# A change to a kernel

A Trainium2 kernel in Tile for eight cores. Each change is traced through the code before it is run; then its result is given, and at the end why.

## The inputs

From the reference program:

~~~python
kernel_name = 'mk_audio_tower_d1_tok_audfeat2048_r4_778e33'
~~~

The reference program's inputs, by name, type and shape, before any split over the cores:

~~~text
x: bfloat16 [64, 125, 64]
L0_tok_W: bfloat16 [1024, 512]
L0_tok_b: bfloat16 [512]
L0_tok_g1: bfloat16 [1024]
L0_tok_b1: bfloat16 [1024]
L0_tok_g2: bfloat16 [512]
L0_tok_b2: bfloat16 [512]
L0_attn_w_gate: bfloat16 [2816, 512]
L0_attn_g_gate: bfloat16 [512]
L0_attn_w_down: bfloat16 [512, 1408]
L0_attn_g_down: bfloat16 [1408]
L0_ffn_router_w: bfloat16 [32, 512]
L0_ffn_w_gate: bfloat16 [32, 512, 192]
L0_ffn_w_up: bfloat16 [32, 512, 192]
L0_ffn_w_down: bfloat16 [32, 192, 512]
~~~

## The kernel

This version passes the check below. Lines that stand in the diff are not repeated here, as marked.

~~~python
import concourse.bass as bass
from concourse import mybir
from concourse.kernels.custom_comms.mesh import (
    tile_mesh_allgather_device,
    tile_mesh_alltoall_device,
    tile_mesh_reducescatter_device,
)
G = [list(range(8))]
A = mybir.AluOpType
AF = mybir.ActivationFunctionType
X = mybir.AxisListType.X
BF = mybir.dt.bfloat16
F16 = mybir.dt.float16
F32 = mybir.dt.float32
E = mybir.EngineType
MAGIC = 12582912.0
OFF = 1536.0
ALL = ("core_a", "core_b", "hbm")
def input_shard_spec():
    return {
        "x": (ALL, None, None),
        "L0_attn_w_down": (ALL, None),
        "L0_attn_g_down": (ALL,),
        "L0_ffn_w_gate": (ALL, None, None),
        "L0_ffn_w_up": (ALL, None, None),
        "L0_ffn_w_down": (ALL, None, None),
    }
def kernel(tc, ins, outs):
    nc = tc.nc
    out = outs[0]
    pid = nc.sync.partition_id()
    T = 56
    with (
        tc.sbuf_pool(name="sb", bufs=1) as sb,
        tc.sbuf_pool(name="wk", bufs=2) as wk,
        tc.psum_pool(name="ps", bufs=2) as pp,
        tc.manual_schedule(engines={E.PE, E.Activation, E.DVE, E.SP}),
    ):
        def ps(shape, dt, tag):
            return pp.tile(shape, dt, name="ps" + tag, tag=tag)
        idf = sb.tile([128, 128], F32, name="idf")
        nc.gpsimd.memset(idf[:], 0.0)
        nc.gpsimd.affine_select(
# ... lines 44 to 64 stand in the diff
            for j in range(2):
                nc.sync.dma_start(
                    out=wg[:, h * 2 + j, :],
                    in_=wgs[bass.ds(pid * 176 + (h * 1408 + j * 88), 88), :],
                )
        mg = sb.tile([128, 4, 4, 192], BF, name="mg")
        mu = sb.tile([128, 4, 4, 192], BF, name="mu")
        md = sb.tile([128, 6, 512], BF, name="md")
        def load_expert(w, n, e, after=None):
            i = nc.sync.dma_start(out=w[:, e], in_=ins[n][e].rearrange("(p k) i -> p k i", k=4))
            if after is not None:
                wait_for(i, after)
        def wait_for(i, after):
            tc.add_manual_dep(i.ins, after.ins.name, mybir.DependencyInfo(mybir.DependencyClass.Sync, mybir.DependencyReason.DATA), reason="dma order")
# ... lines 79 to 91 stand in the diff
                                pattern=[[-4, 8]], channel_multiplier=1)
        nc.gpsimd.affine_select(out=own[:], in_=own[:], compare_op=A.is_ge, fill=0.0, base=3,
                                pattern=[[4, 8]], channel_multiplier=-1)
        lm = sb.tile([32, 8, 4], F32, name="lm")
# ... lines 96 to 103 stand in the diff
        nc.vector.memset(e6[:], 1e-6)
        e5 = sb.tile([128, 1], F32, name="e5")
        nc.vector.memset(e5[:], 1e-5)
        e11 = sb.tile([128, 1], F32, name="e11")
        nc.vector.memset(e11[:], 1e-11)
        poff = sb.tile([128, 1], F32, name="poff")
        nc.vector.memset(poff[:], OFF)
        moff = sb.tile([128, 1], F32, name="moff")
        nc.vector.memset(moff[:], -OFF)
        oneb = sb.tile([128, 1], BF, name="oneb")
        nc.vector.memset(oneb[:], 1.0)
        wnum = sb.tile([128, 2], F32, name="wnum")
        nc.vector.memset(wnum[:, 0:1], 1.0 / (2816 * 512))
        nc.vector.memset(wnum[:, 1:2], 1.0 / (512 * 1408))
        idh = sb.tile([128, 128], F16, name="idh")
        xq = sb.tile([128, 4 * T + 2], BF, name="xq")
# ... lines 120 to 131 stand in the diff
        nc.scalar.activation(out=m3[:, 0:1], in_=ms[:, 1:2], func=AF.Ln, bias=e6[0:T])
        nc.scalar.activation(out=m3[:, 0:1], in_=m3[:, 0:1], func=AF.Exp, scale=0.5)
        gbf = sb.tile([128, 2, 8], F32, name="gbf")
        nc.vector.tensor_copy(out=gbf[:], in_=gb1[:])
        hi = sb.tile([128, 8, 58], BF, name="hi")
        lo = sb.tile([128, 8, T], BF, name="lo")
        xg = sb.tile([128, 8, T], F32, name="xg")
        nc.vector.tensor_copy(out=hi[:, :, 56:58], in_=gb1[:].rearrange("p a k -> p k a"))
        for i in range(2):
            s4 = slice(4 * i, 4 * i + 4)
            nc.vector.tensor_tensor(out=xg[:, s4], in0=xps[:, s4], in1=gbf[:, 0, s4].unsqueeze(2).to_broadcast([128, 4, T]), op=A.mult)
            nc.vector.tensor_copy(out=hi[:, s4, 0:T], in_=xg[:, s4])
            nc.vector.tensor_tensor(out=lo[:, s4], in0=xg[:, s4], in1=hi[:, s4, 0:T], op=A.subtract)
        dg1 = sb.tile([T, 3, T], F32, name="dg1")
        nc.vector.tensor_scalar(out=m3[:, 1:2], in0=ms[:, 1:2], scalar1=1e-6, scalar2=1e-6, op0=A.add, op1=A.mult)
# ... lines 147 to 164 stand in the diff
                    nc.tensor.matmul(yp[:, k, :], w_, hi[:, kk, :], start=(kk == 0 and k == 0), stop=False)
                    nc.tensor.matmul(yp[:, k, 0:T], w_, lo[:, kk, :], start=False, stop=False)
                else:
                    nc.tensor.matmul(yp[:, k, 0:T], w_, lo[:, kk, :], start=False, stop=False)
                    nc.tensor.matmul(yp[:, k, :], w_, hi[:, kk, :], start=False, stop=(k == 3))
        def bc4(ap):
            return ap.unsqueeze(1).to_broadcast([128, 4, T])
        def bct(ap):
            return ap.unsqueeze(2).to_broadcast([128, 4, T])
        def mean4(src, tag):
            m_ = ps([128, T], F32, tag)
            for k in range(4):
                nc.tensor.matmul(m_[:], onm[:], src[:, k, :], start=(k == 0), stop=(k == 3))
# ... lines 178 to 215 stand in the diff
        q2 = sb.tile([128, 4, T], BF, name="q2")
        nc.scalar.activation(out=q2[:], in_=c2[:], func=AF.Square)
        c2b = sb.tile([128, 4, T], BF, name="c2b")
        nc.vector.tensor_copy(out=c2b[:], in_=c2[:])
        Ap = ps([128, T], F32, "D")
        for k in range(4):
            nc.tensor.matmul(Ap[:], G2[:, k, :], c2b[:, k, :], start=(k == 0), stop=(k == 3))
        vt2 = ps([T, 1], F32, "A")
# ... lines 224 to 238 stand in the diff
        nc.scalar.activation(out=r2[:], in_=r2[:], func=AF.Exp, scale=-0.5)
# ... lines 240 to 271 stand in the diff
        nc.gpsimd.tensor_tensor(out=h[:], in0=cg[:], in1=bc4(r2[:]), op=A.mult)
        nc.gpsimd.tensor_tensor(out=h[:], in0=h[:], in1=bct(b2f), op=A.add)
        mx = sb.tile([128, T], F32, name="mx")
        nc.vector.tensor_reduce(out=mx[:], in_=u3[:].rearrange("p k t -> p t k"), op=A.max, axis=X, apply_absolute_value=True)
        vv = sb.tile([T, 1], F32, name="vv")
        nc.vector.scalar_tensor_tensor(out=vv[:], in0=D2[:], scalar=r2t[:], in1=DBs[:], op0=A.mult, op1=A.add)
        nc.vector.scalar_tensor_tensor(out=vv[:], in0=vv[:], scalar=r2t[:], in1=B2[0:T], op0=A.mult, op1=A.add)
        nc.scalar.activation(out=vv[:], in_=vv[:], func=AF.Ln, scale=1.0 + 1e-6, bias=e11[0:T])
        sd3 = sb.tile([T, 1], F32, name="sd3")
        nc.scalar.activation(out=sd3[:], in_=vv[:], func=AF.Exp, scale=0.5)
        rr = sb.tile([T, 1], F32, name="rr")
        nc.scalar.activation(out=rr[:], in_=vv[:], func=AF.Exp, scale=-0.5)
        mt = ps([T, 128], F32, "C")
# ... lines 285 to 290 stand in the diff
        dg = sb.tile([T, T], F32, name="dg")
        nc.vector.tensor_scalar(out=dg[:], in0=idf[0:T, 0:T], scalar1=iv[:], scalar2=127.0, op0=A.mult, op1=A.mult)
        sc = ps([128, T], F32, "D")
        nc.tensor.matmul(sc[:], onf[0:T, :], dg[:], start=True, stop=True)
        al = sb.tile([T, 1], F32, name="al")
# ... lines 296 to 301 stand in the diff
        tile_mesh_allgather_device(tc, xqa[:], xq[:], "R p f -> S p R f", replica_groups=G)
        nc.scalar.preload_act_table_set("silu_and_others")
        rwt = sb.tile([128, 4, 32], BF, name="rwt")
        p_ = ps([128, 4, 32], BF, "C")
# ... lines 306 to 326 stand in the diff
            for a in range(4):
# ... lines 328 to 336 stand in the diff
        for j in range(11):
            nc.tensor.transpose(p_[:, j, :], dq[:, j * 128:(j + 1) * 128], idh[0:64, 0:64])
# ... lines 339 to 348 stand in the diff
        wdf = wda[:].rearrange("p j r o -> p j (r o)")
        alx = sb.tile([T, 2, 4, 8, 14], BF, name="alx")
        for i in range(2):
            (nc.vector, nc.gpsimd)[i].tensor_tensor(
                out=alx[:, i], in0=idb[0:T, 0:T].rearrange("p (t l) -> p t l", t=4).unsqueeze(2).to_broadcast([T, 4, 8, 14]),
                in1=xqa[0:T, :, 224 + i].unsqueeze(1).unsqueeze(3).to_broadcast([T, 4, 8, 14]), op=A.mult)
        alp = ps([112, 4], F32, "C")
# ... lines 356 to 361 stand in the diff
                nc.tensor.matmul(gp[:], xr[:, k, t].rearrange("p r l -> p (r l)"),
                                 wgt[:, k].rearrange("p a o -> p (a o)"), start=(k == 0), stop=(k == 3))
            if t == 0:
                for t_ in range(4):
                    for i in range(2):
# ... lines 367 to 382 stand in the diff
        sq2 = sb.tile([T, 1], F32, name="sq2")
        rs2 = sb.tile([T, 1], F32, name="rs2")
        nc.scalar.preload_act_table_set("natural_log_exp_and_others")
        ssr = nc.vector.tensor_reduce(out=ss2[:], in_=st[:, :, 1], op=A.add, axis=X)
        load_expert(mg, "L0_ffn_w_gate", 3, ssr)
        load_expert(mu, "L0_ffn_w_up", 3)
        nc.sync.dma_start(
            out=md[:], in_=ins["L0_ffn_w_down"].rearrange("e i h -> (e i) h").rearrange("(t p) h -> p t h", p=128)
        )
        nc.scalar.activation(out=ss2[:], in_=ss2[:], func=AF.Ln, scale=1.0 / 1408, bias=e6[0:T])
        nc.scalar.activation(out=sq2[:], in_=ss2[:], func=AF.Exp, scale=0.5)
        nc.vector.tensor_reduce(out=am2[:], in_=st[:, :, 0], op=A.max, axis=X)
        nc.vector.scalar_tensor_tensor(out=am2[:], in0=sq2[:], scalar=1e-5, in1=am2[:], op0=A.mult, op1=A.max)
        nc.scalar.activation(out=rs2[:], in_=ss2[:], func=AF.Exp, scale=-0.5)
        iv2 = sb.tile([T, 1], F32, name="iv2")
# ... lines 398 to 404 stand in the diff
        qt_ = ps([128, 11, T], F16, "A")
        for j in range(11):
            nc.tensor.transpose(qt_[:, j, :], uq[:, j * 128:(j + 1) * 128], idh[0:T, 0:T])
        qT = sb.tile([128, 11, T], BF, name="qT")
        nc.scalar.activation(out=qT[:, 0:5], in_=qt_[:, 0:5], func=AF.Identity, bias=moff[:])
        nc.vector.tensor_scalar(out=qT[:, 5:11], in0=qt_[:, 5:11], scalar1=OFF, scalar2=None, op0=A.subtract)
        bt = ps([128, T], F32, "C")
        nc.tensor.matmul(bt[:], onf[0:T, :], dg2[:], start=True, stop=True)
        bts = sb.tile([128, T], F32, name="bts")
        nc.scalar.copy(out=bts[:], in_=bt[:])
        mgs = sb.tile([128, 2, 4, 128], BF, name="mgs")
        mus = sb.tile([128, 2, 4, 128], BF, name="mus")
        for w, ws in ((mg, mgs), (mu, mus)):
            for i in range(2):
                nc.gpsimd.tensor_copy(out=ws[:, i, :, 0:64], in_=w[:, 2 * i, :, 128:192])
                nc.gpsimd.tensor_copy(out=ws[:, i, :, 64:128], in_=w[:, 2 * i + 1, :, 0:64])
        zp = ps([128, 4, T], F32, "B")
        for k in range(4):
            for j in range(11):
                nc.tensor.matmul(zp[:, k, :], wdf[:, j, k::4], qT[:, j, :], start=(j == 0), stop=(j == 10))
        zs = sb.tile([128, 4, T], F32, name="zs")
        nc.vector.tensor_tensor(out=zs[:], in0=zp[:], in1=bc4(bts[:]), op=A.mult)
        h2 = sb.tile([128, 4, T], BF, name="h2")
        nc.vector.tensor_tensor(out=h2[:], in0=zs[:], in1=h[:], op=A.add)
        m_ = mean4(h2, "C")
        c4 = sb.tile([128, 4, T], BF, name="c4")
        nc.vector.tensor_tensor(out=c4[:], in0=h2[:], in1=bc4(m_[:]), op=A.subtract)
        xa = sb.tile([128, 8, 4, T], BF, name="xa")
        tile_mesh_allgather_device(
            tc, xa[:].rearrange("p r k t -> p r (k t)"), c4[:].rearrange("p k t -> p (k t)"),
            "R p f -> S p R f", replica_groups=G)
        lg = ps([T, 32], F32, "C")
        for k in range(4):
            nc.tensor.matmul(lg[:], c4[:, k, :], rwt[:, k, :], start=(k == 0), stop=(k == 3))
        q4 = sb.tile([128, 4, T], BF, name="q4")
        nc.scalar.activation(out=q4[:], in_=c4[:], func=AF.Square)
        vt4 = ps([T, 1], F32, "D")
        for k in range(4):
            nc.tensor.matmul(vt4[:], q4[:, k, :], onm[:, 0:1], start=(k == 0), stop=(k == 3))
        ls_ = sb.tile([T, 32], F32, name="ls_")
        nc.vector.tensor_copy(out=ls_[:], in_=lg[:])
        m8 = sb.tile([T, 8], F32, name="m8")
        nc.vector.max(out=m8[:], in_=ls_[:])
        rp = sb.tile([T, 32], F32, name="rp")
        nc.vector.match_replace(out=rp[:], in_to_replace=m8[:], in_values=ls_[:], imm_value=-1e30)
        r4 = sb.tile([T, 1], F32, name="r4")
        nc.scalar.activation(out=r4[:], in_=vt4[:], func=AF.Ln, bias=e5[0:T])
        nc.scalar.activation(out=r4[:], in_=r4[:], func=AF.Exp, scale=-0.5)
        nm = sb.tile([T, 1], F32, name="nm")
        nc.vector.tensor_scalar(out=nm[:], in0=m8[:, 0:1], scalar1=r4[:], scalar2=-1.0, op0=A.mult, op1=A.mult)
        ex = sb.tile([T, 32], F32, name="ex")
        nc.scalar.activation(out=ex[:], in_=ls_[:], func=AF.Exp, scale=r4[:], bias=nm[:])
        nc.scalar.preload_act_table_set("silu_and_others")
        sm = sb.tile([T, 1], F32, name="sm")
        we = sb.tile([T, 32], F32, name="we")
        wb = sb.tile([T, 33], BF, name="wb")
        nc.vector.tensor_copy(out=wb[:, 32:33], in_=r4[:])
        nc.vector.scalar_tensor_tensor(out=we[:], in0=rp[:], scalar=-1e29, in1=ex[:], op0=A.is_lt, op1=A.mult, accum_out=sm[:])
        nc.vector.reciprocal(out=sm[:], in_=sm[:])
        nc.vector.tensor_scalar(out=wb[:, 0:32], in0=we[:], scalar1=sm[:], scalar2=r4[:], op0=A.mult, op1=A.mult)
        wtp = ps([33, T], BF, "D")
        nc.tensor.transpose(wtp[:], wb[:], idb[0:T, 0:T])
        wt = sb.tile([33, T], BF, name="wt")
        nc.vector.tensor_copy(out=wt[:], in_=wtp[:])
        wa = sb.tile([33, 8, T], BF, name="wa")
        tile_mesh_allgather_device(tc, wa[:], wt[:], "R p f -> S p R f", replica_groups=G)
        def ecols(w, ws, t, k):
            if t % 3 == 0:
                return w[:, 2 * (t // 3), k, 0:128]
            if t % 3 == 2:
                return w[:, 2 * (t // 3) + 1, k, 64:192]
            return ws[:, t // 3, k, :]
        PARTS = ((0, 40), (40, 16))
# ... lines 478 to 487 stand in the diff
                nc.tensor.matmul(up[:], ecols(mu, mus, t, k), xa[:, :, k, lo_:lo_ + n], start=(k == 0), stop=(k == 3))
            live[p, t] = (gp, up)
        def weights(t):
# ... lines 491 to 516 stand in the diff
            rpt[p] = sb.tile([128, 8, 4 * n], BF, name=f"rpt{p}")
            for k in range(4):
                dp = ps([128, 8 * n], F32, "D")
                for t in range(6):
                    nc.tensor.matmul(dp[:], md[:, t, k::4], hT[p][:, t, :], start=(t == 0), stop=(t == 5))
                dst = acc[p][:, :, k, :]
                src = dp[:].rearrange("p (r t) -> p r t", r=8)
                if k % 2:
                    nc.vector.tensor_copy(out=dst, in_=src)
                else:
                    nc.scalar.copy(out=dst, in_=src)
            tile_mesh_alltoall_device(tc, rpt[p][:], acc[p][:].rearrange("p r k t -> p r (k t)"), replica_groups=G)
        fa = {}
        for p, (lo_, n) in enumerate(PARTS):
            fp = ps([n, 512], F32, "AB"[p])
            for k in range(4):
                nc.tensor.matmul(fp[:, k::4], h2[:, k, lo_:lo_ + n], idb[:], start=(k == 0), stop=False)
            rs = sb.tile([128, 4 * n], BF, name=f"rs{p}")
            with nc.allow_low_precision("sum of eight in fp32, stored bf16"):
                nc.vector.tensor_reduce(out=rs[:], in_=rpt[p][:].rearrange("p r f -> p f r"), op=A.add, axis=X)
            for k in range(4):
                nc.tensor.matmul(fp[:, k::4], rs[:, k * n:(k + 1) * n], idb[:], start=False, stop=(k == 3))
            ft = sb.tile([n, 512], BF, name=f"ft{p}")
            nc.vector.tensor_copy(out=ft[:, 0:256], in_=fp[:, 0:256])
            nc.scalar.copy(out=ft[:, 256:512], in_=fp[:, 256:512])
            fa[p] = sb.tile([n, 8, 512], BF, name=f"fa{p}")
            tile_mesh_allgather_device(tc, fa[p][:], ft[:], "R p f -> S p R f", replica_groups=G)
            nc.sync.dma_start(
                out=out.rearrange("b s h -> (b s) h").rearrange("(r l) h -> l r h", r=8)[lo_:lo_ + n], in_=fa[p][:])
~~~

## The check

Each version is built for the chip and then run in the instruction-level simulator with its race detector on. The run must end, and the outputs must be finite and agree with the reference within bounds. A version can fail by a data race, a semaphore race, a deadlock, NaN or inf, wrong values, a read of memory that it has not written, or a refusal by the build. The simulator fills memory that was never written with NaN and refuses most reads of bytes that still belong to an earlier tile. Tile gives a tile its slot at its first write; tiles of one tag take their slots in the order in which the code first writes them, while other ready work may be reordered; a deadlock over slots is found when the kernel is built. The race detector takes semaphore waits and drains, with what follows from them, as order. Queue order serves between TensorE's matmuls and transposes, except in the row-tile case below; on another engine it does not order a compute instruction's write after an earlier compute instruction's read, whatever the distance. It also counts as data races, when nothing orders them, two engines on one PSUM bank and 32-partition quadrant, reads included; two matmuls from different row tiles of one tiling mode into one bank and quadrant; and two Pool instructions in which different Q7 cores both read or both write the same 16 partitions, the cores being counted from each operand's start partition. A wait on an engine's compute instruction covers its earlier compute instructions. Most reads of SBUF or PSUM bytes last written under another tensor's name are refused, padding included.

## Change 1, to the kernel above

~~~diff
--- before.py
+++ after.py
@@ -44,21 +44,31 @@
             out=idf[:], in_=idf[:], compare_op=A.not_equal, fill=1.0, base=0,
             pattern=[[-1, 128]], channel_multiplier=1,
         )
+        nc.scalar.preload_act_table_set("natural_log_exp_and_others")
+        onm = sb.tile([128, 128], BF, name="onm")
+        nc.vector.memset(onm[:], 1.0 / 512)
+        wz = sb.tile([128, 512], BF, name="wz")
+        nc.vector.memset(wz[:], 0.0)
+        def warm(n):
+            w_ = ps([128, 512], F32, "D")
+            for _ in range(n):
+                nc.tensor.matmul(w_[:], onm[:], wz[:], start=True, stop=True)
         xt = sb.tile([T, 1024], BF, name="xt")
         nc.sync.dma_start(
             out=xt[:, :],
             in_=ins["x"][:, 0:112, :].rearrange("b (q t) f -> b q (t f)", q=7),
         )
         gb1 = sb.tile([128, 2, 8], BF, name="gb1")
-        nc.scalar.dma_start(out=gb1[:, 0, :], in_=ins["L0_tok_g1"].rearrange("(p k) -> p k", k=8))
-        nc.scalar.dma_start(out=gb1[:, 1, :], in_=ins["L0_tok_b1"].rearrange("(p k) -> p k", k=8))
+        nc.sync.dma_start(out=gb1[:, 0, :], in_=ins["L0_tok_g1"].rearrange("(p k) -> p k", k=8))
         W = sb.tile([128, 8, 512], BF, name="W")
         Wv = ins["L0_tok_W"].rearrange("(p k) n -> p k n", k=8)
         for i in range(4):
-            (nc.scalar, nc.sync)[i % 2].dma_start(out=W[:, 2 * i:2 * i + 2], in_=Wv[:, 2 * i:2 * i + 2])
+            nc.sync.dma_start(out=W[:, 2 * i:2 * i + 2], in_=Wv[:, 2 * i:2 * i + 2])
+            if i == 0:
+                nc.sync.dma_start(out=gb1[:, 1, :], in_=ins["L0_tok_b1"].rearrange("(p k) -> p k", k=8))
         v2 = sb.tile([128, 4, 4], BF, name="v2")
         wd = sb.tile([64, 1408], BF, name="wd")
-        nc.scalar.dma_start(out=wd[:], in_=ins["L0_attn_w_down"][:, :])
+        nc.sync.dma_start(out=wd[:], in_=ins["L0_attn_w_down"][:, :])
         wg = sb.tile([88, 4, 512], BF, name="wg")
         wgs = ins["L0_attn_w_gate"]
         for h in range(2):
@@ -79,13 +89,18 @@
         for e in range(2):
             load_expert(mg, "L0_ffn_w_gate", e)
             load_expert(mu, "L0_ffn_w_up", e)
-        nc.scalar.preload_act_table_set("natural_log_exp_and_others")
         for i, nme in enumerate(("L0_tok_b", "L0_tok_g2", "L0_tok_b2", "L0_attn_g_gate")):
             nc.gpsimd.dma_start(out=v2[:, i, :], in_=ins[nme].rearrange("(p k) -> p k", k=4))
         rw = sb.tile([32, 512], BF, name="rw")
         nc.gpsimd.dma_start(out=rw[:], in_=ins["L0_ffn_router_w"][:, :])
         gdn = sb.tile([112, 176], BF, name="gdn")
         nc.gpsimd.dma_start(out=gdn[:], in_=ins["L0_attn_g_down"].rearrange("(a n) -> a n", a=1).to_broadcast([112, 176]))
+        v2f = sb.tile([128, 4, 4], F32, name="v2f")
+        nc.gpsimd.tensor_copy(out=v2f[:], in_=v2[:])
+        bb, g2f, b2f, ggf = (v2f[:, i, :] for i in range(4))
+        G2 = sb.tile([128, 4, 128], BF, name="G2")
+        nc.gpsimd.tensor_tensor(out=G2[:], in0=onm[:].unsqueeze(1).to_broadcast([128, 4, 128]),
+                                in1=g2f.unsqueeze(2).to_broadcast([128, 4, 128]), op=A.mult)
         own = sb.tile([32, 8], F32, name="own")
         nc.gpsimd.memset(own[:], 1.0)
         nc.gpsimd.affine_select(out=own[:], in_=own[:], compare_op=A.is_ge, fill=0.0, base=0,
@@ -96,8 +111,9 @@
         nc.gpsimd.memset(lm[:], 0.0)
         nc.gpsimd.affine_select(out=lm[:], in_=lm[:], compare_op=A.not_equal, fill=1.0, base=0,
                                 pattern=[[-4, 8], [-1, 4]], channel_multiplier=1)
-        onm = sb.tile([128, 128], BF, name="onm")
-        nc.vector.memset(onm[:], 1.0 / 512)
+        sel = sb.tile([33, 7, 128], BF, name="sel")
+        nc.gpsimd.memset(sel[:], 0.0)
+        nc.gpsimd.memset(sel[32:33, 6, :], 1.0)
         onf = sb.tile([128, 128], F32, name="onf")
         nc.vector.memset(onf[:], 1.0)
         e6 = sb.tile([128, 1], F32, name="e6")
@@ -120,12 +136,15 @@
         nc.vector.memset(xq[:, 224:226], 0.0)
         idb = sb.tile([128, 128], BF, name="idb")
         nc.vector.tensor_copy(out=idb[:], in_=idf[:])
+        nc.vector.tensor_copy(out=idh[:], in_=idf[:])
         bs = sb.tile([T, 2, 6], F32, name="bs")
         for i in range(2):
             nc.vector.bn_stats(out=bs[:, i, :], in_=xt[:, i * 512:(i + 1) * 512])
+        warm(5)
         xps = ps([128, 8, T], BF, "A")
         for k in range(8):
             nc.tensor.transpose(xps[:, k, :], xt[:, k::8], idb[0:T, 0:T])
+        warm(3)
         ms = sb.tile([T, 2], F32, name="ms")
         nc.vector.bn_aggr(out=ms[:], in_=bs[:].rearrange("p a b -> p (a b)"))
         m3 = sb.tile([T, 2], F32, name="m3")
@@ -147,18 +166,13 @@
         nc.vector.tensor_scalar(out=dg1[:, 0, :], in0=idf[0:T, 0:T], scalar1=ms[:, 0:1], scalar2=-1.0, op0=A.mult, op1=A.mult)
         nc.vector.tensor_scalar(out=dg1[:, 1, :], in0=idf[0:T, 0:T], scalar1=m3[:, 0:1], scalar2=None, op0=A.mult)
         nc.vector.tensor_scalar(out=dg1[:, 2, :], in0=idf[0:T, 0:T], scalar1=m3[:, 1:2], scalar2=None, op0=A.mult)
-        bp = ps([128, 3, T], F32, "C")
-        nc.tensor.matmul(bp[:], onf[0:T, :], dg1[:], start=True, stop=True)
-        bcs = sb.tile([128, 3, T], F32, name="bcs")
-        nc.scalar.copy(out=bcs[:], in_=bp[:])
-        v2f = sb.tile([128, 4, 4], F32, name="v2f")
-        nc.vector.tensor_copy(out=v2f[:], in_=v2[:])
-        bb, g2f, b2f, ggf = (v2f[:, i, :] for i in range(4))
-        G2 = sb.tile([128, 4, 128], BF, name="G2")
-        nc.gpsimd.tensor_tensor(out=G2[:], in0=onm[:].unsqueeze(1).to_broadcast([128, 4, 128]),
-                                in1=g2f.unsqueeze(2).to_broadcast([128, 4, 128]), op=A.mult)
         yp = ps([128, 4, 58], F32, "B")
         for kk in range(8):
+            if kk == 6:
+                bp = ps([128, 3, T], F32, "C")
+                nc.tensor.matmul(bp[:], onf[0:T, :], dg1[:], start=True, stop=True)
+                bcs = sb.tile([128, 3, T], F32, name="bcs")
+                nc.scalar.copy(out=bcs[:], in_=bp[:])
             for k in range(4):
                 w_ = W[:, kk, k::4]
                 if kk < 7:
@@ -178,38 +192,32 @@
             return m_
         bm = ps([128, 4], F32, "C")
         nc.tensor.matmul(bm[:], onf[:], b2f, start=True, stop=True)
-        ls = sb.tile([32, 4], F32, name="ls")
-        nc.vector.tensor_reduce(out=ls[:], in_=lm[:].rearrange("p c l -> p l c"), op=A.add, axis=X)
-        sel = sb.tile([33, 7, 128], BF, name="sel")
-        nc.vector.tensor_scalar(out=ls[:], in0=ls[:], scalar1=own[:, bass.ds(nc.vector.partition_id(), 1)], scalar2=None, op0=A.mult)
-        nc.gpsimd.memset(sel[:], 0.0)
-        nc.gpsimd.memset(sel[32:33, 6, :], 1.0)
-        nc.gpsimd.tensor_copy(out=sel[0:32, 0:6].rearrange("p a b -> p (a b)").rearrange("p (l i) -> p l i", l=4),
-                              in_=ls[:].unsqueeze(2).to_broadcast([32, 4, 192]))
         awd = sb.tile([64, 1408], BF, name="awd")
         nc.vector.tensor_scalar(out=awd[:].bitcast(mybir.dt.uint16), in0=wd[:].bitcast(mybir.dt.uint16), scalar1=0x7FFF, scalar2=None, op0=A.bitwise_and)
         cd = sb.tile([128, 4, 2], F32, name="cd")
         nc.vector.tensor_copy(out=cd[:], in_=yp[:, :, 56:58])
-        nc.vector.tensor_tensor(out=cd[:, :, 1], in0=cd[:, :, 1], in1=bb, op=A.add)
+        nc.gpsimd.tensor_tensor(out=cd[:, :, 1], in0=cd[:, :, 1], in1=bb, op=A.add)
+        pd = sb.tile([128, 4, T], F32, name="pd")
+        nc.gpsimd.tensor_tensor(out=pd[:], in0=bc4(bcs[:, 1, :]), in1=bct(cd[:, :, 1]), op=A.mult)
         y = sb.tile([128, 4, T], F32, name="y")
-        for k in range(4):
-            nc.vector.scalar_tensor_tensor(out=y[:, k, :], in0=bcs[:, 0, :], scalar=cd[:, k, 0:1], in1=yp[:, k, 0:T], op0=A.mult, op1=A.add)
-        for k in range(4):
-            nc.vector.scalar_tensor_tensor(out=y[:, k, :], in0=bcs[:, 1, :], scalar=cd[:, k, 1:2], in1=y[:, k, :], op0=A.mult, op1=A.add)
+        nc.vector.tensor_tensor(out=y[:], in0=bc4(bcs[:, 0, :]), in1=bct(cd[:, :, 0]), op=A.mult)
+        nc.vector.tensor_tensor(out=y[:], in0=yp[:, :, 0:T], in1=y[:], op=A.add)
+        nc.vector.tensor_tensor(out=y[:], in0=y[:], in1=pd[:], op=A.add)
         yb = sb.tile([128, 4, T], BF, name="yb")
         nc.vector.tensor_copy(out=yb[:], in_=y[:])
         awg = sb.tile([88, 4, 512], BF, name="awg")
-        nc.vector.tensor_scalar(out=awg[:].bitcast(mybir.dt.uint16), in0=wg[:].bitcast(mybir.dt.uint16), scalar1=0x7FFF, scalar2=None, op0=A.bitwise_and)
+        U16 = mybir.dt.uint16
+        nc.vector.tensor_scalar(out=awg[:, 0:2].bitcast(U16), in0=wg[:, 0:2].bitcast(U16), scalar1=0x7FFF, scalar2=None, op0=A.bitwise_and)
+        j4 = sb.tile([128, 4], F32, name="j4")
         bmean = sb.tile([128, 1], F32, name="bmean")
-        nc.vector.tensor_reduce(out=bmean[:], in_=bm[:], op=A.add, axis=X)
-        nc.vector.tensor_scalar(out=bmean[:], in0=bmean[:], scalar1=1.0 / 512, scalar2=None, op0=A.mult)
+        nc.scalar.activation(out=j4[:], in_=bm[:], func=AF.Identity, scale=1.0 / 512, accum_out=bmean[:])
         b2c = sb.tile([128, 2, 4], F32, name="b2c")
-        nc.vector.tensor_scalar(out=b2c[:, 0, :], in0=b2f, scalar1=bmean[:], scalar2=None, op0=A.subtract)
-        nc.vector.tensor_tensor(out=b2c[:, 1, :], in0=b2c[:, 0, :], in1=b2c[:, 0, :], op=A.mult)
+        nc.gpsimd.tensor_scalar(out=b2c[:, 0, :], in0=b2f, scalar1=bmean[:], scalar2=None, op0=A.subtract)
+        nc.gpsimd.tensor_tensor(out=b2c[:, 1, :], in0=b2c[:, 0, :], in1=b2c[:, 0, :], op=A.mult)
         bgg = sb.tile([128, 4], F32, name="bgg")
-        nc.vector.tensor_tensor(out=bgg[:], in0=b2c[:, 0, :], in1=ggf, op=A.mult)
+        nc.gpsimd.tensor_tensor(out=bgg[:], in0=b2c[:, 0, :], in1=ggf, op=A.mult)
         b2s = sb.tile([128, 4], F32, name="b2s")
-        nc.vector.tensor_scalar(out=b2s[:], in0=b2c[:, 0, :], scalar1=2.0 / 512, scalar2=None, op0=A.mult)
+        nc.gpsimd.tensor_scalar(out=b2s[:], in0=b2c[:, 0, :], scalar1=2.0 / 512, scalar2=0.0, op0=A.mult, op1=A.add)
         m_ = mean4(yb, "C")
         c2 = sb.tile([128, 4, T], F32, name="c2")
         nc.vector.tensor_tensor(out=c2[:], in0=y[:], in1=bc4(m_[:]), op=A.subtract)
@@ -224,15 +232,16 @@
         v_ = mean4(q2, "C")
         for k in range(4):
             nc.tensor.matmul(vt2[:], q2[:, k, :], onm[:, 0:1], start=(k == 0), stop=(k == 3))
+        B2p = ps([128, 4], F32, "C")
+        nc.tensor.matmul(B2p[:], onf[:], b2c[:, 1, :], start=True, stop=True)
+        cg = sb.tile([128, 4, T], F32, name="cg")
+        nc.vector.tensor_tensor(out=cg[:], in0=c2[:], in1=bct(g2f), op=A.mult)
+        nc.vector.tensor_scalar(out=awg[:, 2:4].bitcast(U16), in0=wg[:, 2:4].bitcast(U16), scalar1=0x7FFF, scalar2=None, op0=A.bitwise_and)
         pt = ps([128, 2], F32, "D")
         for j in range(11):
             nc.tensor.matmul(pt[:, 1:2], awd[:, j * 128:(j + 1) * 128], oneb[0:64, :], start=(j == 0), stop=(j == 10))
         for j in range(16):
             nc.tensor.matmul(pt[:, 0:1], awg[:, j // 4, (j % 4) * 128:(j % 4 + 1) * 128], oneb[0:88, :], start=(j == 0), stop=(j == 15))
-        B2p = ps([128, 4], F32, "C")
-        nc.tensor.matmul(B2p[:], onf[:], b2c[:, 1, :], start=True, stop=True)
-        cg = sb.tile([128, 4, T], F32, name="cg")
-        nc.vector.tensor_tensor(out=cg[:], in0=c2[:], in1=bct(g2f), op=A.mult)
         r2 = sb.tile([128, T], F32, name="r2")
         nc.vector.tensor_tensor(out=r2[:], in0=v_[:], in1=bcs[:, 2, :], op=A.add)
         nc.scalar.activation(out=r2[:], in_=r2[:], func=AF.Ln)
@@ -240,32 +249,31 @@
         d3 = sb.tile([128, 4, T], F32, name="d3")
         nc.vector.tensor_tensor(out=d3[:], in0=cg[:], in1=bc4(Ap[:]), op=A.subtract)
         B2 = sb.tile([128, 1], F32, name="B2")
-        nc.vector.tensor_reduce(out=B2[:], in_=B2p[:], op=A.add, axis=X)
-        nc.vector.tensor_scalar(out=B2[:], in0=B2[:], scalar1=1.0 / 512, scalar2=None, op0=A.mult)
+        nc.scalar.activation(out=j4[:], in_=B2p[:], func=AF.Identity, scale=1.0 / 512, accum_out=B2[:])
         r2t = sb.tile([T, 1], F32, name="r2t")
         nc.vector.tensor_tensor(out=r2t[:], in0=vt2[:], in1=m3[:, 1:2], op=A.add)
         u3 = sb.tile([128, 4, T], F32, name="u3")
         nc.vector.tensor_tensor(out=u3[:], in0=d3[:], in1=bct(ggf), op=A.mult)
         nc.scalar.activation(out=r2t[:], in_=r2t[:], func=AF.Ln)
         nc.scalar.activation(out=r2t[:], in_=r2t[:], func=AF.Exp, scale=-0.5)
+        q3 = sb.tile([128, 4, T], BF, name="q3")
+        nc.scalar.activation(out=q3[:], in_=d3[:], func=AF.Square)
+        DB = ps([T, 1], F32, "A")
+        for k in range(4):
+            nc.tensor.matmul(DB[:], d3[:, k, :], b2s[:, k:k + 1], start=(k == 0), stop=(k == 3))
         part = sb.tile([128, 2], F32, name="part")
         nc.scalar.copy(out=part[:], in_=pt[:])
-        q3 = sb.tile([128, 4, T], BF, name="q3")
-        nc.scalar.activation(out=q3[:], in_=d3[:], func=AF.Square)
+        DBs = sb.tile([T, 1], F32, name="DBs")
+        nc.scalar.copy(out=DBs[:], in_=DB[:])
         pt2 = ps([128, 2], F32, "A")
         nc.tensor.matmul(pt2[:], onf[:], part[:], start=True, stop=True)
         pts = sb.tile([128, 2], F32, name="pts")
         nc.scalar.copy(out=pts[:], in_=pt2[:])
         pta = sb.tile([128, 8, 2], F32, name="pta")
         tile_mesh_allgather_device(tc, pta[:], pts[:], "R p f -> S p R f", replica_groups=G)
-        DB = ps([T, 1], F32, "A")
-        for k in range(4):
-            nc.tensor.matmul(DB[:], d3[:, k, :], b2s[:, k:k + 1], start=(k == 0), stop=(k == 3))
         D2 = ps([T, 1], F32, "D")
         for k in range(4):
             nc.tensor.matmul(D2[:], q3[:, k, :], onm[:, 0:1], start=(k == 0), stop=(k == 3))
-        DBs = sb.tile([T, 1], F32, name="DBs")
-        nc.scalar.copy(out=DBs[:], in_=DB[:])
         nc.vector.tensor_tensor(out=u3[:], in0=u3[:], in1=bc4(r2[:]), op=A.mult)
         nc.vector.tensor_tensor(out=u3[:], in0=u3[:], in1=bct(bgg[:]), op=A.add)
         h = sb.tile([128, 4, T], F32, name="h")
@@ -285,6 +293,14 @@
         nc.tensor.transpose(mt[:], mx[:], idf[:])
         am = sb.tile([T, 1], F32, name="am")
         nc.vector.tensor_reduce(out=am[:], in_=mt[:], op=A.max, axis=X)
+        sw = sb.tile([128, 2], F32, name="sw")
+        siv = sb.tile([128, 2], F32, name="siv")
+        swr = nc.vector.tensor_reduce(out=sw[:], in_=pta[:].rearrange("p r f -> p f r"), op=A.add, axis=X)
+        load_expert(mg, "L0_ffn_w_gate", 2, swr)
+        load_expert(mu, "L0_ffn_w_up", 2)
+        nc.vector.tensor_tensor(out=sw[:], in0=sw[:], in1=wnum[:], op=A.mult)
+        nc.vector.tensor_scalar(out=sw[:], in0=sw[:], scalar1=1e-5, scalar2=None, op0=A.max)
+        nc.vector.reciprocal(out=siv[:], in_=sw[:])
         nc.vector.scalar_tensor_tensor(out=am[:], in0=sd3[:], scalar=1e-5, in1=am[:], op0=A.mult, op1=A.max)
         iv = sb.tile([T, 1], F32, name="iv")
         nc.vector.reciprocal(out=iv[:], in_=am[:])
@@ -296,6 +312,9 @@
         nc.vector.tensor_scalar(out=al[:], in0=am[:], scalar1=rr[:], scalar2=1.0 / 127.0, op0=A.mult, op1=A.mult)
         nc.vector.tensor_copy(out=xq[0:T, 224:225], in_=al[:])
         nc.vector.tensor_tensor(out=xq[0:T, 225:226], in0=al[:], in1=xq[0:T, 224:225], op=A.subtract)
+        wq = sb.tile([88, 4, 512], F16, name="wq")
+        wqf = wq[:].rearrange("p a d -> p (a d)")
+        nc.vector.tensor_scalar(out=wq[:, 0:2], in0=wg[:, 0:2], scalar1=siv[0:88, 0:1], scalar2=OFF, op0=A.mult, op1=A.add)
         nc.vector.tensor_tensor(out=u3[:], in0=u3[:], in1=bc4(sc[:]), op=A.mult)
         nc.vector.tensor_scalar(out=xq[:, 0:224], in0=u3[:].rearrange("p k t -> p (k t)"), scalar1=MAGIC, scalar2=MAGIC, op0=A.add, op1=A.subtract)
         xqa = sb.tile([128, 8, 4 * T + 2], BF, name="xqa")
@@ -306,21 +325,10 @@
         for k in range(4):
             nc.tensor.transpose(p_[:, k, :], rw[:, k::4], idb[0:32, 0:32])
         nc.scalar.copy(out=rwt[:], in_=p_[:])
-        sw = sb.tile([128, 2], F32, name="sw")
-        siv = sb.tile([128, 2], F32, name="siv")
-        nc.vector.tensor_copy(out=idh[:], in_=idf[:])
-        swr = nc.vector.tensor_reduce(out=sw[:], in_=pta[:].rearrange("p r f -> p f r"), op=A.add, axis=X)
-        load_expert(mg, "L0_ffn_w_gate", 2, swr)
-        load_expert(mu, "L0_ffn_w_up", 2)
-        nc.vector.tensor_tensor(out=sw[:], in0=sw[:], in1=wnum[:], op=A.mult)
-        nc.vector.tensor_scalar(out=sw[:], in0=sw[:], scalar1=1e-5, scalar2=None, op0=A.max)
-        nc.vector.reciprocal(out=siv[:], in_=sw[:])
-        wq = sb.tile([88, 4, 512], F16, name="wq")
-        wqf = wq[:].rearrange("p a d -> p (a d)")
-        nc.vector.tensor_scalar(out=wqf, in0=wg[:].rearrange("p a d -> p (a d)"), scalar1=siv[0:88, 0:1], scalar2=OFF, op0=A.mult, op1=A.add)
-        nc.vector.tensor_scalar(out=wqf, in0=wqf, scalar1=OFF + 1, scalar2=OFF - 1, op0=A.min, op1=A.max)
+        nc.scalar.activation(out=wq[:, 2:4], in_=wg[:, 2:4], func=AF.Identity, scale=siv[0:88, 0:1], bias=poff[0:88])
+        for a in range(2):
+            nc.vector.tensor_scalar(out=wq[:, 2 * a:2 * a + 2], in0=wq[:, 2 * a:2 * a + 2], scalar1=OFF + 1, scalar2=OFF - 1, op0=A.min, op1=A.max)
         dq = sb.tile([64, 1408], F16, name="dq")
-        nc.scalar.activation(out=dq[:], in_=wd[:], func=AF.Identity, scale=siv[0:64, 1:2], bias=poff[0:64])
         wgt = sb.tile([128, 4, 4, 88], BF, name="wgt")
         for k in range(4):
             p_ = ps([128, 4, 88], F16, "D")
@@ -328,9 +336,11 @@
                 nc.tensor.transpose(p_[:, a, :], wq[:, a, k::4], idh[0:88, 0:88])
             if k % 2 == 0:
                 nc.vector.tensor_scalar(out=wgt[:, k], in0=p_[:], scalar1=OFF, scalar2=None, op0=A.subtract)
-                if k == 0:
+                if k == 2:
                     nc.vector.tensor_scalar(out=dq[:], in0=dq[:], scalar1=OFF + 1, scalar2=OFF - 1, op0=A.min, op1=A.max)
             else:
+                if k == 1:
+                    nc.scalar.activation(out=dq[:], in_=wd[:], func=AF.Identity, scale=siv[0:64, 1:2], bias=poff[0:64])
                 nc.scalar.activation(out=wgt[:, k], in_=p_[:], func=AF.Identity, bias=moff[:])
         wdt = sb.tile([128, 11, 64], BF, name="wdt")
         p_ = ps([128, 11, 64], F16, "D")
@@ -339,10 +349,7 @@
         xr = sb.tile([128, 4, 4, 8, 14], BF, name="xr")
         for k in range(4):
             src = xqa[:, :, k * T:(k + 1) * T].rearrange("p r (t l) -> p t r l", t=4)
-            if k == 3:
-                nc.scalar.copy(out=xr[:, k], in_=src)
-            else:
-                nc.vector.tensor_copy(out=xr[:, k], in_=src)
+            nc.vector.tensor_copy(out=xr[:, k], in_=src)
         nc.scalar.activation(out=wdt[:], in_=p_[:], func=AF.Identity, bias=moff[:])
         wda = sb.tile([128, 11, 8, 64], BF, name="wda")
         tile_mesh_allgather_device(tc, wda[:], wdt[:], "R p j o -> S p j R o", replica_groups=G)
@@ -356,6 +363,10 @@
         als = sb.tile([112, 4], F32, name="als")
         pay = sb.tile([112, 4, 178], BF, name="pay")
         sf = sb.tile([112, 4], F32, name="sf")
+        us = []
+        def square(t):
+            j_ = wk.tile([112, 176], BF, name="j_")
+            nc.scalar.activation(out=j_[:], in_=us[t][:], func=AF.Square, accum_out=sf[:, t:t + 1])
         for t in range(4):
             gp = ps([112, 352], F32, "AB"[t % 2])
             for k in range(4):
@@ -367,16 +378,23 @@
                         nc.tensor.matmul(alp[:, t_:t_ + 1], alx[:, i, t_].rearrange("p r l -> p (r l)"), oneb[0:T, :], start=(i == 0), stop=(i == 1))
                 nc.vector.tensor_scalar(out=als[:], in0=alp[:], scalar1=sw[0:112, 0:1], scalar2=None, op0=A.mult)
             s_ = wk.tile([112, 176], BF, name="s_")
-            u_ = wk.tile([112, 176], BF, name="u_")
-            j_ = wk.tile([112, 176], BF, name="j_")
+            u_ = sb.tile([112, 176], BF, name=f"u_{t}")
             nc.scalar.activation(out=s_[:], in_=gp[:, 0:176], func=AF.Silu, scale=als[:, t:t + 1])
             nc.vector.scalar_tensor_tensor(out=u_[:], in0=gp[:, 176:352], scalar=als[:, t:t + 1], in1=s_[:], op0=A.mult, op1=A.mult)
             nc.vector.tensor_tensor(out=pay[:, t, 0:176], in0=u_[:], in1=gdn[:], op=A.mult)
-            nc.scalar.activation(out=j_[:], in_=u_[:], func=AF.Square, accum_out=sf[:, t:t + 1])
+            us.append(u_)
+            if t:
+                square(t - 1)
             nc.vector.tensor_reduce(out=pay[:, t, 176:177], in_=pay[:, t, 0:176], op=A.max, axis=X, apply_absolute_value=True)
+        square(3)
         nc.vector.tensor_copy(out=pay[:, :, 177], in_=sf[:])
         ua = sb.tile([T, 8, 178], BF, name="ua")
         tile_mesh_alltoall_device(tc, ua[:], pay[:], "R (S p) t f -> S (t p) R f", replica_groups=G)
+        ls = sb.tile([32, 4], F32, name="ls")
+        nc.vector.tensor_reduce(out=ls[:], in_=lm[:].rearrange("p c l -> p l c"), op=A.add, axis=X)
+        nc.vector.tensor_scalar(out=ls[:], in0=ls[:], scalar1=own[:, bass.ds(nc.vector.partition_id(), 1)], scalar2=None, op0=A.mult)
+        nc.vector.tensor_copy(out=sel[0:32, 0:6].rearrange("p a b -> p (a b)").rearrange("p (l i) -> p l i", l=4),
+                              in_=ls[:].unsqueeze(2).to_broadcast([32, 4, 192]))
         st = ua[:, :, 176:178]
         am2 = sb.tile([T, 1], F32, name="am2")
         ss2 = sb.tile([T, 1], F32, name="ss2")
@@ -398,7 +416,8 @@
         nc.vector.reciprocal(out=iv2[:], in_=am2[:])
         nc.vector.tensor_scalar(out=iv2[:], in0=iv2[:], scalar1=127.0, scalar2=None, op0=A.mult)
         uq = sb.tile([T, 1408], F16, name="uq")
-        nc.vector.tensor_scalar(out=uq[:].rearrange("p (r f) -> p r f", r=8), in0=ua[:, :, 0:176], scalar1=iv2[:], scalar2=OFF, op0=A.mult, op1=A.add)
+        for i in range(2):
+            nc.vector.tensor_scalar(out=uq[:, i * 704:(i + 1) * 704].rearrange("p (r f) -> p r f", r=4), in0=ua[:, 4 * i:4 * i + 4, 0:176], scalar1=iv2[:], scalar2=OFF, op0=A.mult, op1=A.add)
         nc.vector.tensor_scalar(out=am2[:], in0=am2[:], scalar1=rs2[:], scalar2=1.0 / 127.0, op0=A.mult, op1=A.mult)
         dg2 = sb.tile([T, T], F32, name="dg2")
         nc.vector.tensor_scalar(out=dg2[:], in0=idf[0:T, 0:T], scalar1=am2[:], scalar2=sw[0:T, 1:2], op0=A.mult, op1=A.mult)
@@ -478,10 +497,10 @@
         wr = sb.tile([128, 7, 8, T], BF, name="wr")
         hT = [sb.tile([128, 6, 8 * n], BF, name=f"hT{i}") for i, (lo_, n) in enumerate(PARTS)]
         live = {}
-        def gate_up(p, t):
+        def gate_up(p, t, tg):
             lo_, n = PARTS[p]
-            gp = ps([128, 8 * n], F32, "A")
-            up = ps([128, 8 * n], F32, "B")
+            gp = ps([128, 8 * n], F32, tg[0])
+            up = ps([128, 8 * n], F32, tg[1])
             for k in range(4):
                 nc.tensor.matmul(gp[:], ecols(mg, mgs, t, k), xa[:, :, k, lo_:lo_ + n], start=(k == 0), stop=(k == 3))
             for k in range(4):
@@ -491,26 +510,37 @@
             wp = ps([128, 448], F32, "C")
             nc.tensor.matmul(wp[:], sel[:, t], wa[:].rearrange("p r t -> p (r t)"), start=True, stop=True)
             nc.scalar.copy(out=wr[:, t].rearrange("p r t -> p (r t)"), in_=wp[:])
-        def glu(p, t):
-            gp, up = live.pop((p, t))
+        v3 = lambda a: a.rearrange("p (r t) -> p r t", r=8)
+        sil = {}
+        def glu1(p, t):
             lo_, n = PARTS[p]
-            v3 = lambda a: a.rearrange("p (r t) -> p r t", r=8)
             s_ = wk.tile([128, 8 * n], BF, name=f"ms{p}")
+            nc.vector.tensor_tensor(out=v3(s_[:]), in0=v3(live[p, t][0][:]), in1=wr[:, 6, :, lo_:lo_ + n], op=A.mult)
+            nc.scalar.activation(out=s_[:], in_=s_[:], func=AF.Silu)
+            sil[p, t] = s_
+        def glu2(p, t):
+            lo_, n = PARTS[p]
             v_ = wk.tile([128, 8 * n], BF, name=f"mv{p}")
-            nc.vector.tensor_tensor(out=v3(s_[:]), in0=v3(gp[:]), in1=wr[:, 6, :, lo_:lo_ + n], op=A.mult)
-            nc.scalar.activation(out=s_[:], in_=s_[:], func=AF.Silu)
-            nc.vector.tensor_tensor(out=v3(v_[:]), in0=v3(s_[:]), in1=wr[:, t, :, lo_:lo_ + n], op=A.mult)
-            nc.vector.tensor_tensor(out=hT[p][:, t, :], in0=up[:], in1=v_[:], op=A.mult)
+            nc.vector.tensor_tensor(out=v3(v_[:]), in0=v3(sil.pop((p, t))[:]), in1=wr[:, t, :, lo_:lo_ + n], op=A.mult)
+            nc.vector.tensor_tensor(out=hT[p][:, t, :], in0=live.pop((p, t))[1][:], in1=v_[:], op=A.mult)
         order = [(p, t) for p in range(2) for t in range(6)]
+        tags = [("A", "B"), ("A", "B"), ("D", "D")] + [("A", "B")] * 9
         for i, (p, t) in enumerate(order):
-            gate_up(p, t)
-            if i == 1:
+            gate_up(p, t, tags[i])
+            if i < 2:
+                continue
+            if i == 2:
                 weights(6)
-            if 1 <= i <= 6:
-                weights(i - 1)
-            if i:
-                glu(*order[i - 1])
-        glu(1, 5)
+                weights(0)
+                glu1(*order[0])
+                weights(1)
+                glu1(*order[1])
+                glu2(*order[0])
+            if 2 <= i <= 5:
+                weights(i)
+            glu1(*order[i])
+            glu2(*order[i - 1])
+        glu2(1, 5)
         acc, rpt = {}, {}
         for p, (lo_, n) in enumerate(PARTS):
             acc[p] = sb.tile([128, 8, 4, n], BF, name=f"acc{p}")
~~~

### Trace

1. Hunks in order.
   - Setup: `onm`, new `wz` [128,512] and `warm` (PSUM tag D) move in early. Loads of `gb1`, `W`, `wd` go from the ACT queue to SP, and the table preload moves up.
   - `v2f` goes to Pool, and it and `G2` come early; the `sel` memsets move up.
   - `idh` is written early; `warm(5)` and `warm(3)` surround the `xps` transposes.
   - `bp`/`bcs` move into the `yp` loop at kk == 6.
   - `cd`, new `pd`, `y`, `awg` halves; `bmean` and `B2` become ACT accumulations through `j4`; `b2c`, `bgg`, `b2s` go to Pool.
   - `B2p` and `cg` go before `pt`; `DB` goes before `pt2` (tag A).
   - `sw`/`siv` move up; `wq` is split between DVE and ACT; `dq` moves; `xr` is all DVE.
   - `square`, `u_{t}`; `ls` moves late and the `sel` copy goes to DVE; `uq` halves.
   - `gate_up` gets tags, and `glu` splits into `glu1`/`glu2`.

2. `warm`. Output is [128,512] F32 = 2048 bytes, one bank; `onm[:]` is 128 x 128 and `wz` 128 x 512, both memset by DVE earlier. No engine reads `w_`. Tag D has two slots: warm(5) D0, warm(3) D1, `Ap` D0, `pt` D1, `D2` D0, `sc` D1. The earlier writers of D0 and D1 are matmuls over all 128 rows on the same PE queue, and TensorE order serves there. `D2` needs `Ap` read by the `d3` op, and `sc` needs `pt` read by `part`; both readers are coded earlier. No cycle.

3. Loads on SP. Every consumer (`hi`, `gbf`, `W` matmuls, `awd`, `dq`) still reads a tile whose writer comes earlier in the code. `gb1[:, 1]` is issued at i == 0, so both rows of `gb1` are written. The only wait added on SP is `load_expert(mg, ..., 2, swr)`, seen in step 7.

4. `yp` with `bp` inside. `bp` is tag C and `yp` tag B, so they lie in different banks. The `yp` start flag clears only its own bank, so `bp`'s `start=True` at kk == 6 does not touch the open group; the Trainium skill's PSUM page limits the clear to the output's bank and quadrants. `bp` waits for `dg1` (DVE, coded before) and `m3` (ACT, coded before). `bcs` is copied by ACT before any `y` op. C slots: `bp` C0, `bm` C1, `m_` C0 (after `bcs`), `v_` C1 (after the `bmean` activation reads `bm`), `B2p` C0 (after `c2`), `mt` C1 (after `r2`). Each reader precedes the next tenant.

5. Pool arithmetic. `cd`, `pd`, `b2c`, `bgg`, `b2s` have only SBUF operands: `cd` is copied from `yp` by DVE, `bcs` by ACT, `v2f` by Pool. GpSimd therefore sees no PSUM. `bc4` and `bct` are defined after the `yp` loop and before `pd`. DVE reads `cd[:, :, 0]` while Pool writes `cd[:, :, 1]`: the words are disjoint, four bytes apart at stride eight. The value is unchanged: bcs0·cd0 + yp + bcs1·(cd1+bb). `yp` is the only PSUM input of its op.
   Is `tensor_scalar` legal on Pool with a [P,1] pointer? The Trainium skill does not say; nothing printed shows a refusal.

6. `bmean` and `B2`. ACT Identity with scale 1/512 sums four columns into `accum_out`, which equals the removed reduce and multiply. `j4` is written twice and read by nobody; both writes are ACT writes of one tile, a dependence Tile tracks. Order: PE `bm` → ACT → Pool `b2c` → PE `B2p` → ACT `B2`. PE reaches `B2p` after `v_`, so no instruction needs a later one.

7. `DB`, `pt2`, `sw`. A slots: `xps` A0, `vt2` A1, `DB` A0, `pt2` A1 once DVE's `r2t` reads `vt2`. ACT runs q3, `part`, `DBs`, `pts`; PE runs `pt`, `DB`, `pt2`, `D2`. `part` needs `pt`, which is earlier on PE; `DBs` needs `DB`, which does not wait on `part`. Then the `pta` gather is emitted, and only afterwards does DVE reduce `pta` and SP wait on `swr`. The `xqa` gather comes later and is needed by nothing before it. No circular wait, on one core or between cores.

8. `wq`/`dq`. DVE writes `wq[:, 0:2]` and ACT `wq[:, 2:4]`, then DVE clamps each half before any transpose. All four planes are written; `siv` and `poff` are written earlier. D slots: `p_` k=0 is read by DVE, k=1 by ACT after it writes `dq`, k=2 by DVE, and then DVE clamps `dq`. `dq` comes before its clamp, and the j transposes come after. `idh` is written well before.

9. `sel` on Pool. `memset(sel[:])` covers 33 partitions from 0, so partition 32 is its core 2. `memset(sel[32:33, 6, :])` starts at 32, so core 0 writes it. Can these two race? They overlap in bytes, a write-after-write that Tile tracks and turns into a semaphore wait. Rows 0:32 are then written by a DVE copy, cross-engine and tracked. Partition 32, planes 0..5, stays zero; plane 6 is 1.
   Does the removed Pool copy take away a needed wait? Its only partner was `sel`, and the matmul now waits for DVE. Later Pool ops write other bytes (`cd`, `pd`), though core 2 then writes partitions 32–47 of other tensors. Read literally over partitions, an unordered pair could be counted; over memory it is not. This remains the least certain place.

10. `square`. `u_0`..`u_3` are separate tiles. ACT runs Silu0, Silu1, square0, Silu2, square1, Silu3, square2, square3. Each square reads a `u_` written one trip earlier, and `sf` columns 0..3 are all filled before the `pay` copy. `gp` takes A0, B1, A1, B0, with readers as before.

11. `uq` halves: 704 = 4·176, ranges 0:704 and 704:1408, both written. `ls`: `lm` and `own` are Pool tiles written early; 768 = 4·192 matches.

12. Expert loop slots. Trip 0 takes A1/B0, trip 1 A0/B1, trip 2 both D banks (`vt4` and `wtp` are already read). PE then runs wp6, wp0, wp1, wp2 on C's two slots. ACT runs copy6, copy0, silu0, copy1, silu1, copy2, silu2. DVE runs s0, s1, v0, h0, s2, v1, h1. wp1 needs copy6, s0 needs copy6, and silu0 needs s0: no cycle. Tag `ms0`: s0 and s1 fill two slots, and s2 comes after v0 has read s0. Trip 3 takes A1/B0 after glu1(0) and glu2(0); trip 4 takes A0/B1 after glu2(1), coded at trip 2; trip 5 needs glu2(3), coded at trip 4; trip 11 needs glu2(9), coded at trip 10. `weights(t)` for 0..6 each run once before use. The last `glu2(1, 5)` pops the final entries, and all of `hT` is written.

13. Weighing. No cycle, unwritten read or value change was found. Space growth is about 3 KiB of small tiles. The riskiest new access is Pool work following the `sel[32:33, 6, :]` memset; distinct bytes and Tile's tracked overlap on `sel[:]` close it for memory. The forecast is a pass, with residual risk in a Pool race or a Pool operand rule.

Verdict before the run: it passes the check (chance of passing: 71 in 100).

### Result

The version passed the check.

## Why change 1 passed

A near version read memory that it had not written, or went out of bounds:

~~~text
concourse.bass_interp.WorkerFailure: Worker process crashed during simulation: 1 (exit code 1), 2 (exit code 1), 3 (exit code 1), 4 (exit code 1), 5 (exit code 1), 6 (exit code 1), 7 (exit code 1), 8 (exit code 1)
Worker 1 raised RuntimeError: Attempt to read data for sbuf tensor awg_317 (id: 50) accessed memory that's uninitialized
(The other workers' errors are in this exception's `raised`, and on stderr.)
~~~

From that version to this one:

~~~diff
--- before.py
+++ after.py
@@ -235,4 +235,7 @@
         B2p = ps([128, 4], F32, "C")
         nc.tensor.matmul(B2p[:], onf[:], b2c[:, 1, :], start=True, stop=True)
+        cg = sb.tile([128, 4, T], F32, name="cg")
+        nc.vector.tensor_tensor(out=cg[:], in0=c2[:], in1=bct(g2f), op=A.mult)
+        nc.vector.tensor_scalar(out=awg[:, 2:4].bitcast(U16), in0=wg[:, 2:4].bitcast(U16), scalar1=0x7FFF, scalar2=None, op0=A.bitwise_and)
         pt = ps([128, 2], F32, "D")
         for j in range(11):
@@ -240,7 +243,4 @@
         for j in range(16):
             nc.tensor.matmul(pt[:, 0:1], awg[:, j // 4, (j % 4) * 128:(j % 4 + 1) * 128], oneb[0:88, :], start=(j == 0), stop=(j == 15))
-        cg = sb.tile([128, 4, T], F32, name="cg")
-        nc.vector.tensor_tensor(out=cg[:], in0=c2[:], in1=bct(g2f), op=A.mult)
-        nc.vector.tensor_scalar(out=awg[:, 2:4].bitcast(U16), in0=wg[:, 2:4].bitcast(U16), scalar1=0x7FFF, scalar2=None, op0=A.bitwise_and)
         r2 = sb.tile([128, T], F32, name="r2")
         nc.vector.tensor_tensor(out=r2[:], in0=v_[:], in1=bcs[:, 2, :], op=A.add)
~~~

The riskiest place is the split of `awg`. The old kernel masked all four planes in one DVE op, well before the `pt` matmuls. The change masks `awg[:, 0:2]` there and leaves `awg[:, 2:4]` for later, while the matmul loop reads `awg[:, j // 4, ...]` for j = 0 to 15. From j = 8 on, that is plane 2 or 3.

Here the line `nc.vector.tensor_scalar(out=awg[:, 2:4].bitcast(U16), ...)` is coded before the loop, so each read has an earlier write to depend on, and Tile makes PE wait for DVE.

The near version codes the same op after the loop. Tile takes dependencies from the order in which the code traces accesses, so a later write gives only a write-after-read order: the matmuls go first and the mask waits for them. Its message names `awg` as uninitialized. The first such read is likely the matmul at j = 8, since the message names no instruction.

The rule is that a write must be coded before the read it feeds. It follows from Tile's tracking of accesses and is confirmed by the message. The two versions differ only in where `cg` and this mask stand.

On a chip. No chip run of this version is shown, and a pass in the simulator leaves that open.

The trace in hindsight. The forecast was right, but no step closed the `awg` halves: step 1 names them, step 3 checks `awd`, and step 8 checks the similar split of `wq` only. The deciding order, mask of `awg[:, 2:4]` before the matmuls of j = 8 to 15, was never followed.

Step 3 is false in "The only wait added on SP": the wait on `swr` stood in the old kernel and was moved earlier.

Step 9 is false in "Its only partner was `sel`": the removed Pool copy also read `ls`, which DVE writes, so a wait on DVE went too.

The pass settles, for the check, the two doubts left open: `tensor_scalar` on Pool with the `bmean` pointer is accepted, and the `sel` memsets raise no race.

To carry over. When one op that fills a tile is split into parts and a part is moved later, check for each part that it is still coded before the first read of its own slice, running the reader's index to its last value.
